# A change to a kernel

A Trainium2 kernel in Tile for eight cores. Each change is traced through the code before it is run; then its result is given, and at the end why.

## The inputs

From the reference program:

~~~python
kernel_name = 'mk_hybrid_d1_jaxref_r8_17b80a'
~~~

The reference program's inputs, by name, type and shape, before any split over the cores:

~~~text
L0_attn_a_x: bfloat16 [8, 256, 128]
L0_attn_a_norm_w: bfloat16 [128]
L0_attn_a_norm_b: bfloat16 [128]
L0_attn_a_W_in: bfloat16 [512, 128]
L0_attn_a_conv_w: bfloat16 [256, 4]
L0_attn_a_conv_b: bfloat16 [256]
L0_attn_a_W_dt: bfloat16 [256, 256]
L0_attn_a_b_dt: bfloat16 [256]
L0_attn_a_W_B: bfloat16 [16, 256]
L0_attn_a_W_C: bfloat16 [16, 256]
L0_attn_a_D: bfloat16 [256]
L0_attn_a_A_log: bfloat16 [256, 16]
L0_attn_a_W_out: bfloat16 [128, 256]
L0_attn_b_W_attn: bfloat16 [128, 384]
L0_attn_b_b_attn: bfloat16 [384]
L0_attn_b_W_proj: bfloat16 [128, 128]
L0_attn_b_b_proj: bfloat16 [128]
L0_ffn_Wr1: bfloat16 [128, 32]
L0_ffn_br1: bfloat16 [32]
L0_ffn_Wr2: bfloat16 [32, 8]
L0_ffn_br2: bfloat16 [8]
L0_ffn_Ws1: bfloat16 [128, 512]
L0_ffn_bs1: bfloat16 [512]
L0_ffn_Ws2: bfloat16 [512, 128]
L0_ffn_bs2: bfloat16 [128]
L0_ffn_We1: bfloat16 [8, 128, 512]
L0_ffn_be1: bfloat16 [8, 512]
L0_ffn_We2: bfloat16 [8, 512, 128]
L0_ffn_be2: bfloat16 [8, 128]
~~~

## The kernel

This version passes the check below.

~~~python
from concourse import bass, mybir
F32 = mybir.dt.float32
BF = mybir.dt.bfloat16
U32 = mybir.dt.uint32
AF = mybir.ActivationFunctionType
ALU = mybir.AluOpType
AX = mybir.AxisListType
EPS = 1e-5
NEG = -1.0e30
P = 128
NB = 2
def input_shard_spec():
    return {"L0_attn_a_x": (("core_a", "core_b", "hbm"), None, None)}
def kernel(tc, ins, outs):
    nc = tc.nc
    I = {k[3:]: v for k, v in ins.items()}
    out = outs[0]
    ctx = [
        tc.sbuf_pool(name="const", bufs=1),
        tc.sbuf_pool(name="work", bufs=2),
        tc.tile_pool(name="pss", bufs=8, space=bass.MemoryType.PSUM),
        tc.manual_schedule(engines={mybir.EngineType.Activation}),
    ]
    cp, wp, ps, _ = [c.__enter__() for c in ctx]
    def ct(shape, dt=BF, name=None):
        return cp.tile(shape, dt, name=name)
    def wt(shape, dt=BF, name=None, bufs=None):
        kw = {} if bufs is None else {"bufs": bufs}
        return wp.tile(shape, dt, name=name, tag=name, **kw)
    def sm(name):
        return ps.tile([P, 512], F32, name=name, tag="sm")
    mm = nc.tensor.matmul
    g = nc.gpsimd
    V = nc.vector
    S = nc.scalar
    flat = lambda ap: ap.rearrange("p a b -> p (a b)")
    def table(name):
        S.preload_act_table_set(name)
    EXPLN = "natural_log_exp_and_others"
    SILU = "silu_and_others"
    x_sb = ct([P, NB, P], name="x_sb")
    nc.sync.dma_start(out=x_sb[:], in_=I["attn_a_x"][0].rearrange("(b p) c -> p b c", p=P))
    w_in = ct([P, 4, P], name="w_in")
    nc.sync.dma_start(out=w_in[:], in_=I["attn_a_W_in"][:, :].rearrange("(m p) d -> p m d", p=P))
    w_dt = ct([P, 2, 256], name="w_dt")
    nc.sync.dma_start(out=w_dt[:], in_=I["attn_a_W_dt"][:, :].rearrange("(m p) d -> p m d", p=P))
    conv_w = ct([P, 2, 4], name="conv_w")
    S.dma_start(out=conv_w[:], in_=I["attn_a_conv_w"][:, :].rearrange("(m p) k -> p m k", p=P))
    a_log = ct([P, 2, 16], name="a_log")
    S.dma_start(out=a_log[:], in_=I["attn_a_A_log"][:, :].rearrange("(m p) n -> p m n", p=P))
    table(EXPLN)
    ones = ct([P, P], name="ones")
    V.memset(ones[:], 1.0)
    ident = ct([P, P], name="ident")
    g.affine_select(out=ident[:], in_=ones[:], compare_op=ALU.is_equal, fill=0.0, base=0,
                    pattern=[[-1, P]], channel_multiplier=1)
    def col2(key, name, eng):
        t = ct([P, 2], name=name)
        eng.dma_start(out=t[:], in_=I[key][:].rearrange("(m p) -> p m", p=P))
        return t
    nw = ct([P, 2], name="nw")
    g.dma_start(out=nw[:, 0:1], in_=I["attn_a_norm_w"][:].rearrange("(p o) -> p o", o=1))
    g.dma_start(out=nw[:, 1:2], in_=I["attn_a_norm_b"][:].rearrange("(p o) -> p o", o=1))
    conv_b = col2("attn_a_conv_b", "conv_b", g)
    b_dt = col2("attn_a_b_dt", "b_dt", g)
    Dv = col2("attn_a_D", "Dv", g)
    w_bc = ct([32, 256], name="w_bc")
    nc.sync.dma_start(out=w_bc[0:16, :], in_=I["attn_a_W_B"][:, :])
    nc.sync.dma_start(out=w_bc[16:32, :], in_=I["attn_a_W_C"][:, :])
    w_out = ct([P, 256], name="w_out")
    nc.sync.dma_start(out=w_out[:], in_=I["attn_a_W_out"][:, :])
    NW = 9 * 512 + 384 + 32
    wraw = ct([P, NW], name="wraw")
    wp0 = ct([P, NW], name="wp0")
    OA, OR = 9 * 512, 9 * 512 + 384
    nc.sync.dma_start(out=wraw[:, OR:OR + 32], in_=I["ffn_Wr1"][:, :])
    nc.sync.dma_start(out=wraw[:, 4096:4608], in_=I["ffn_Ws1"][:, :])
    for h in range(2):
        nc.sync.dma_start(out=wraw[:, h * 2048:h * 2048 + 2048].rearrange("c (e i) -> c e i", e=4),
                          in_=I["ffn_We1"][4 * h:4 * h + 4].rearrange("e c i -> c e i"))
    wr2 = ct([33, 8], name="wr2")
    nc.sync.dma_start(out=wr2[0:32, :], in_=I["ffn_Wr2"][:, :])
    nc.sync.dma_start(out=wr2[32:33, :], in_=I["ffn_br2"][:].rearrange("(o e) -> o e", o=1))
    w2 = ct([P, 9, 4, P], name="w2")
    nc.sync.dma_start(out=w2[:, 8], in_=I["ffn_Ws2"][:, :].rearrange("(m p) c -> p m c", p=P))
    for h in range(2):
        for e in range(4 * h, 4 * h + 4):
            nc.sync.dma_start(out=w2[:, e], in_=I["ffn_We2"][e].rearrange("(m p) c -> p m c", p=P))
    nc.sync.dma_start(out=wraw[:, OA:OA + 384], in_=I["attn_b_W_attn"][:, :])
    bias2 = ct([P, P], name="bias2")
    V.memset(bias2[:], 0.0)
    nc.sync.dma_start(out=bias2[0:8, :], in_=I["ffn_be2"][:, :])
    nc.sync.dma_start(out=bias2[8:9, :], in_=I["ffn_bs2"][:].rearrange("(o c) -> o c", o=1))
    w_pr = ct([P, P], name="w_pr")
    nc.sync.dma_start(out=w_pr[:], in_=I["attn_b_W_proj"][:, :])
    b_pr = ct([1, P], name="b_pr")
    nc.sync.dma_start(out=b_pr[:], in_=I["attn_b_b_proj"][:].rearrange("(o c) -> o c", o=1))
    ea = ct([P, 2, 16], name="ea")
    S.activation(out=ea[:], in_=a_log[:], func=AF.Exp)
    nega = ct([P, 2, 16], name="nega")
    g.tensor_scalar(out=nega[:], in0=ea[:], scalar1=-1.0, scalar2=0.0, op0=ALU.mult, op1=ALU.add)
    cwd = ct([P, 2, 4, P], name="cwd")
    wx = ct([P, 2, 4, P], name="wx")
    wz = ct([P, 2, P], name="wz")
    wo = ct([P, 2, P], name="wo")
    wdt = ct([P, 2, 256], name="wdt")
    wbc = ct([P, 2, 32], name="wbc")
    diagA = ct([P, 2, 16, P], name="diagA")
    diagD = ct([P, 2, P], name="diagD")
    def prep1():
        for i in range(2):
            V.tensor_tensor(out=cwd[:, i], in0=ident[:].unsqueeze(1).to_broadcast([P, 4, P]),
                            in1=conv_w[:, i].unsqueeze(2).to_broadcast([P, 4, P]), op=ALU.mult)
        for i in range(2):
            t = sm("pw")
            mm(t[:], lhsT=w_in[:, i, :], rhs=flat(cwd[:, i]), start=True, stop=True)
            V.tensor_copy(out=flat(wx[:, i]), in_=t[:])
        t = sm("pw")
        for i in range(2):
            mm(t[:, i * P:(i + 1) * P], lhsT=w_in[:, 2 + i, :], rhs=ident[:], start=True, stop=True)
        for kt in range(2):
            mm(t[:, 256 + kt * 32:288 + kt * 32], lhsT=w_bc[:, kt * P:kt * P + P], rhs=ident[0:32, 0:32], start=True, stop=True)
        V.tensor_copy(out=flat(wz[:]), in_=t[:, 0:256])
        V.tensor_copy(out=flat(wbc[:]), in_=t[:, 256:320])
        t = sm("pw")
        for kt in range(2):
            for mt in range(2):
                mm(t[:, kt * 256 + mt * P: kt * 256 + mt * P + P], lhsT=w_dt[:, mt, kt * P:kt * P + P], rhs=ident[:], start=True, stop=True)
        V.tensor_copy(out=flat(wdt[:]), in_=t[:])
    def prep_diagA(i, eng):
        for q in range(4):
            eng.tensor_tensor(out=diagA[:, i, 4 * q:4 * q + 4], in0=ident[:].unsqueeze(1).to_broadcast([P, 4, P]),
                              in1=nega[:, i, 4 * q:4 * q + 4].unsqueeze(2).to_broadcast([P, 4, P]), op=ALU.mult)
    def prep2():
        g.tensor_tensor(out=diagD[:], in0=ident[:].unsqueeze(1).to_broadcast([P, 2, P]),
                        in1=Dv[:].unsqueeze(2).to_broadcast([P, 2, P]), op=ALU.mult)
        t = sm("pw")
        for i in range(2):
            mm(t[:, i * P:(i + 1) * P], lhsT=w_out[:, i * P:(i + 1) * P], rhs=ident[:], start=True, stop=True)
        S.copy(out=flat(wo[:]), in_=t[:, 0:256])
    zeros = ct([P, P], name="zeros")
    maskq = ct([P, P], name="maskq")
    maskk = ct([P, P], name="maskk")
    sel4 = ct([P, 4, P], name="sel4")
    i4 = ct([P, 4], F32, name="i4")
    iota8 = ct([P, 8], F32, name="iota8")
    tmat = ct([P, P], name="tmat")
    def consts2():
        g.memset(zeros[:], 0.0)
        g.affine_select(out=maskq[:], in_=zeros[:], compare_op=ALU.is_ge, fill=NEG, base=0,
                        pattern=[[-1, P]], channel_multiplier=1)
        g.affine_select(out=maskk[:], in_=zeros[:], compare_op=ALU.is_ge, fill=NEG, base=0,
                        pattern=[[1, P]], channel_multiplier=-1)
        V.tensor_reduce(out=i4[:], in_=ident[:].rearrange("p (j r) -> p r j", j=4)[:, 0:4, :], op=ALU.add, axis=AX.X)
        g.tensor_copy(out=sel4[:], in_=i4[:].unsqueeze(2).to_broadcast([P, 4, P]))
        g.iota(iota8[:], pattern=[[1, 8]], base=0, channel_multiplier=0, allow_small_or_imprecise_dtypes=True)
        g.tensor_copy(out=tmat[:], in_=ident[:])
        g.memset(tmat[0:1, :], -1.0)
        g.memset(tmat[0:1, 0:1], 0.0)
        g.memset(q_pad[:], 0.0)
        g.memset(k_pad[:], 0.0)
        g.memset(mneg[:], 0.0)
        g.memset(wb[:], 0.0)
    def wprep(k):
        o = k * 512
        w = min(512, NW - o)
        t = sm("pwp")
        mm(t[:, 0:w], lhsT=tmat[:], rhs=wraw[:, o:o + w], start=True, stop=True)
        S.copy(out=wp0[:, o:o + w], in_=t[:, 0:w])
        if k < 8:
            src = I["ffn_be1"][k:k + 1, :]
        elif k == 8:
            src = I["ffn_bs1"][:].rearrange("(o i) -> o i", o=1)
        if k < 9:
            nc.sync.dma_start(out=wp0[0:1, o:o + w], in_=src)
        else:
            nc.sync.dma_start(out=wp0[0:1, OA:OA + 384], in_=I["attn_b_b_attn"][:].rearrange("(o c) -> o c", o=1))
            nc.sync.dma_start(out=wp0[0:1, OR:OR + 32], in_=I["ffn_br1"][:].rearrange("(o c) -> o c", o=1))
    xnT = ct([P, 3 + NB * P], name="xnT")
    V.memset(xnT[:, 0:3], 0.0)
    hlast = ct([P, 32], F32, name="hlast")
    q_pad = ct([P, 16, 32], name="q_pad")
    k_pad = ct([P, 16, 32], name="k_pad")
    mneg = ct([P, 4, 32], name="mneg")
    wb = ct([P, P], name="wb")
    v_aug = ct([P, NB, 16, 9], name="v_aug")
    V.memset(v_aug[:], 1.0)
    kT = ct([P, NB, 4, P], name="kT")
    onesr = ones[0:1, :]
    wall = ct([P, NB, 9], F32, name="wall")
    V.memset(wall[:], 1.0)
    hr = ct([33, NB, P], name="hr")
    V.memset(hr[32:33], 1.0)
    epsc = ct([P, 1], F32, name="epsc")
    V.memset(epsc[:], EPS)
    xns = [ct([P, P], name=f"xn{q}") for q in range(3)]
    for t in xns:
        V.memset(t[:, 0:1], 1.0)
    xn_next = [0]
    def stats(xin):
        st = wt([P, 6], F32, "st")
        V.bn_stats(out=st[:], in_=xin)
        mv = wt([P, 2], F32, "mv")
        V.bn_aggr(out=mv[:], in_=st[:])
        return mv
    def rsqrt(v):
        l = wt([P, 1], F32, "rsl", bufs=4)
        S.activation(out=l[:], in_=v, func=AF.Ln, bias=epsc[:])
        r = wt([P, 1], F32, "rsr", bufs=4)
        S.activation(out=r[:], in_=l[:], func=AF.Exp, scale=-0.5)
        return r
    def ln_T(xin):
        mv = stats(xin)
        r = rsqrt(mv[:, 1:2])
        xn = xns[xn_next[0] % 3]
        xn_next[0] += 1
        V.tensor_scalar(out=xn[:, 1:P], in0=xin[:, 1:P], scalar1=mv[:, 0:1], scalar2=r[:], op0=ALU.subtract, op1=ALU.mult)
        t = sm("pt")
        mm(t[:, 0:P], lhsT=xn[:], rhs=ident[:], start=True, stop=True)
        xT = wt([P, P], BF, "xT")
        S.copy(out=xT[:], in_=t[:, 0:P])
        return xT
    M = [dict() for _ in range(NB)]
    def mamba_ln(b):
        m = M[b]
        t0 = b * P
        xb = x_sb[:, b, :]
        mv = stats(xb)
        r1 = rsqrt(mv[:, 1:2])
        v1 = wt([P, 1], F32, "v1")
        V.tensor_scalar(out=v1[:], in0=mv[:, 1:2], scalar1=r1[:], scalar2=r1[:], op0=ALU.mult, op1=ALU.mult)
        r2 = rsqrt(v1[:])
        xc0 = wt([P, P], F32, "xc0")
        V.tensor_scalar(out=xc0[:], in0=xb, scalar1=mv[:, 0:1], scalar2=r1[:], op0=ALU.subtract, op1=ALU.mult)
        xn = wt([P, P], BF, "xn")
        V.tensor_scalar(out=xn[:], in0=xc0[:], scalar1=r2[:], scalar2=None, op0=ALU.mult)
        m["res"] = wt([P, P], F32, "res")
        g.tensor_tensor(out=m["res"][:], in0=xc0[:], in1=xb, op=ALU.add)
        t = sm("pt")
        mm(t[:, 0:P], lhsT=xn[:], rhs=ident[:], start=True, stop=True)
        V.tensor_scalar(out=xnT[:, 3 + t0:3 + t0 + P], in0=t[:, 0:P], scalar1=nw[:, 0:1], scalar2=nw[:, 1:2], op0=ALU.mult, op1=ALU.add)
    def mamba_in(b):
        m = M[b]
        t0 = b * P
        px = sm("px")
        for i in range(2):
            for k in range(4):
                mm(px[:, i * P:i * P + P], lhsT=wx[:, i, k, :], rhs=xnT[:, t0 + k:t0 + k + P], start=(k == 0), stop=(k == 3))
        for i in range(2):
            mm(px[:, 256 + i * P:256 + i * P + P], lhsT=wz[:, i, :], rhs=xnT[:, 3 + t0:3 + t0 + P], start=True, stop=True)
        xc = m["xc"] = wt([P, 2, P], BF, "xc")
        for i in range(2):
            S.activation(out=xc[:, i, :], in_=px[:, i * P:i * P + P], func=AF.Silu, bias=conv_b[:, i:i + 1])
        zs = m["zs"] = wt([P, 2, P], BF, "zs")
        S.activation(out=flat(zs[:]), in_=px[:, 256:512], func=AF.Silu)
    def mamba_dt(b):
        m = M[b]
        xc = m["xc"]
        pd = sm("pd")
        for mt in range(2):
            for kt in range(2):
                mm(pd[:, mt * P:mt * P + P], lhsT=wdt[:, kt, mt * P:mt * P + P], rhs=xc[:, kt, :], start=(kt == 0), stop=(kt == 1))
        pbt = sm("pbt")
        for kt in range(2):
            mm(pbt[:, 0:32], lhsT=xc[:, kt, :], rhs=wbc[:, kt, :], start=(kt == 0), stop=(kt == 1))
        uc = wt([P, 2, P], F32, "uc")
        for i in range(2):
            V.tensor_scalar(out=uc[:, i, :], in0=pd[:, i * P:i * P + P], scalar1=b_dt[:, i:i + 1], scalar2=40.0, op0=ALU.add, op1=ALU.min)
        bct = wt([P, 32], F32, "bct")
        V.tensor_copy(out=bct[:], in_=pbt[:, 0:32])
        eu = wt([P, 2, P], F32, "eu")
        S.activation(out=eu[:], in_=uc[:], func=AF.Exp)
        lu = wt([P, 2, P], F32, "lu")
        S.activation(out=lu[:], in_=eu[:], func=AF.Ln, bias=1.0)
        dt = m["dt"] = wt([P, 2, P], BF, "dt")
        for i in range(2):
            V.scalar_tensor_tensor(out=dt[:, i, :], in0=pd[:, i * P:i * P + P], scalar=b_dt[:, i:i + 1], in1=lu[:, i, :], op0=ALU.add, op1=ALU.max)
        dtx = wt([P, 2, P], BF, "dtx")
        V.tensor_tensor(out=dtx[:], in0=dt[:], in1=xc[:], op=ALU.mult)
        if b > 0:
            ad0 = wt([P, 2, 16], F32, "ad0")
            V.tensor_tensor(out=ad0[:], in0=nega[:], in1=dt[:, :, 0:1].to_broadcast([P, 2, 16]), op=ALU.mult)
            m["a0"] = wt([P, 2, 16], F32, "a0")
            S.activation(out=m["a0"][:], in_=ad0[:], func=AF.Exp)
        V.memset(dt[:, :, 0:1], 1.0e30)
        t = sm("pdt")
        for i in range(2):
            mm(t[:, i * P:i * P + P], lhsT=dtx[:, i, :], rhs=ident[:], start=True, stop=True)
        dxt = m["dxt"] = wt([P, 2, P], BF, "dxt")
        V.tensor_copy(out=flat(dxt[:]), in_=t[:, 0:256])
        m["dB"] = wt([P, 16, P], BF, "dB")
        m["dC"] = wt([P, 16, P], BF, "dC")
        for q in range(4):
            (V if b == 0 else g).tensor_tensor(out=m["dB"][:, 4 * q:4 * q + 4], in0=ident[:].unsqueeze(1).to_broadcast([P, 4, P]),
                            in1=bct[:, 4 * q:4 * q + 4].unsqueeze(2).to_broadcast([P, 4, P]), op=ALU.mult)
            g.tensor_tensor(out=m["dC"][:, 4 * q:4 * q + 4], in0=ident[:].unsqueeze(1).to_broadcast([P, 4, P]),
                            in1=bct[:, 16 + 4 * q:20 + 4 * q].unsqueeze(2).to_broadcast([P, 4, P]), op=ALU.mult)
        m["Cb"] = wt([P, 16, P], BF, "Cb")
        m["at"] = {}
    def mamba_exp(b, q, i):
        m = M[b]
        pa = sm("pa")
        for k in range(4):
            mm(pa[:, k * P:k * P + P], lhsT=diagA[:, i, 4 * q + k, :], rhs=m["dt"][:, i, :], start=True, stop=True)
        at = m["at"][(q, i)] = wt([P, 512], F32, "at", bufs=16)
        S.activation(out=at[:], in_=pa[:], func=AF.Exp)
    def mamba_cb(b, q):
        m = M[b]
        t = sm("pcb")
        mm(t[:], lhsT=ones[:], rhs=flat(m["dC"][:, 4 * q:4 * q + 4]), start=True, stop=True)
        S.copy(out=flat(m["Cb"][:, 4 * q:4 * q + 4]), in_=t[:])
    def mamba_scan(b, q, i):
        m = M[b]
        if "py" not in m:
            m["py"] = sm("py")
            if b > 0:
                m["a0h"] = wt([P, 2, 16], BF, "a0h")
        py = m["py"]
        pbx = sm("pbx")
        mm(pbx[:], lhsT=m["dxt"][:, i, :], rhs=flat(m["dB"][:, 4 * q:4 * q + 4]), start=True, stop=(b == 0))
        if b > 0:
            s = slice(4 * q, 4 * q + 4)
            g.tensor_tensor(out=m["a0h"][:, i, s], in0=m["a0"][:, i, s], in1=hlast[:].rearrange("p (i n) -> p i n", i=2)[:, i, s], op=ALU.mult)
            mm(pbx[:].rearrange("p (n t) -> p n t", n=4)[:, :, 0], lhsT=ident[:], rhs=m["a0h"][:, i, s], start=False, stop=True)
        h = wt([P, 4, P], BF, "h", bufs=4)
        V.tensor_tensor_scan(out=flat(h[:]), data0=m["at"][(q, i)][:], data1=pbx[:], initial=0.0, op0=ALU.mult, op1=ALU.add)
        if b + 1 < NB:
            g.tensor_copy(out=hlast[:, i * 16 + 4 * q:i * 16 + 4 * q + 4].unsqueeze(2), in_=h[:, :, P - 1:P])
        hc = wt([P, 4, P], BF, "hc", bufs=4)
        V.tensor_tensor(out=hc[:], in0=h[:], in1=m["Cb"][:, 4 * q:4 * q + 4], op=ALU.mult)
        m.setdefault("hc", {})[(q, i)] = hc
        if q == 3 and False:
            pass
    def mamba_y(b, q, i):
        m = M[b]
        py, hc = m["py"], m["hc"][(q, i)]
        for k in range(4):
            mm(py[:, i * P:i * P + P], lhsT=ident[:], rhs=hc[:, k, :], start=(q == 0 and k == 0), stop=False)
        if q == 3:
            mm(py[:, i * P:i * P + P], lhsT=diagD[:, i, :], rhs=m["xc"][:, i, :], start=False, stop=True)
    def mamba_out(b):
        m = M[b]
        yg = wt([P, 2, P], BF, "yg")
        V.tensor_tensor(out=flat(yg[:]), in0=m["py"][:, 0:256], in1=flat(m["zs"][:]), op=ALU.mult)
        po = sm("po")
        for i in range(2):
            mm(po[:, 0:P], lhsT=yg[:, i, :], rhs=wo[:, i, :], start=(i == 0), stop=(i == 1))
        x1 = wt([P, P], F32, "x1")
        V.tensor_tensor(out=x1[:], in0=po[:, 0:P], in1=m["res"][:], op=ALU.add)
        return x1
    def ffn_pre(b, xin):
        xT = ln_T(xin[:])
        t = sm("prt")
        mm(t[0:32, 0:P], lhsT=wp0[:, OR:OR + 32], rhs=xT[:], start=True, stop=True)
        V.tensor_scalar(out=hr[0:32, b, :], in0=t[0:32, 0:P], scalar1=0.0, scalar2=None, op0=ALU.max)
        mm(t[:, 256:264], lhsT=hr[:, b, :], rhs=wr2[:], start=True, stop=True)
        lg = wt([P, 8], F32, "lg")
        V.tensor_copy(out=lg[:], in_=t[:, 256:264])
        mx = wt([P, 8], F32, "mx")
        ix = wt([P, 8], U32, "ix")
        V.max_with_indices(out_max=mx[:], out_indices=ix[:], in_=lg[:])
        ixf = wt([P, 2], F32, "ixf")
        V.tensor_copy(out=ixf[:], in_=ix[:, 0:2])
        mn = wt([P, 1], F32, "mn")
        V.tensor_scalar(out=mn[:], in0=mx[:, 0:1], scalar1=-1.0, scalar2=None, op0=ALU.mult)
        ee = wt([P, 8], F32, "ee")
        ss = wt([P, 1], F32, "ss")
        S.activation(out=ee[:], in_=mx[:], func=AF.Exp, bias=mn[:], accum_out=ss[:])
        rs = wt([P, 1], F32, "rs")
        V.reciprocal(out=rs[:], in_=ss[:])
        dg = wt([P, 1], F32, "dg")
        V.scalar_tensor_tensor(out=dg[:], in0=ee[:, 1:2], scalar=1.0, in1=rs[:], op0=ALU.subtract, op1=ALU.mult)
        eg = wt([P, 1], F32, "eg")
        S.activation(out=eg[:], in_=dg[:], func=AF.Exp, scale=0.5)
        w12 = wt([P, 2], F32, "w12")
        e1 = wt([P, 1], F32, "e1")
        V.tensor_scalar(out=e1[:], in0=eg[:], scalar1=1.0, scalar2=None, op0=ALU.add)
        V.reciprocal(out=w12[:, 0:1], in_=e1[:])
        V.tensor_tensor(out=w12[:, 1:2], in0=w12[:, 0:1], in1=eg[:], op=ALU.mult)
        wv = wall[:, b, :]
        ta = wt([P, 8], F32, "ta")
        V.tensor_scalar(out=ta[:], in0=iota8[:], scalar1=ixf[:, 0:1], scalar2=w12[:, 0:1], op0=ALU.is_equal, op1=ALU.mult)
        tb = wt([P, 8], F32, "tb")
        V.tensor_scalar(out=tb[:], in0=iota8[:], scalar1=ixf[:, 1:2], scalar2=w12[:, 1:2], op0=ALU.is_equal, op1=ALU.mult)
        V.tensor_tensor(out=wv[:, 0:8], in0=ta[:], in1=tb[:], op=ALU.add)
        V.tensor_copy(out=wb[:, 0:9], in_=wv)
        t2 = sm("pwt")
        mm(t2[:, 0:P], lhsT=wb[:], rhs=ident[:], start=True, stop=True)
        wT = wt([P, P], BF, "wT")
        V.tensor_copy(out=wT[:], in_=t2[:, 0:P])
        return xT, wT, wv
    def ffn_main(b, xin, pre, name):
        xT, wT, wv = pre
        xo = xin
        order = list(range(8)) + [8]
        for k, e in enumerate(order):
            ph = sm("ph")
            for c in range(4):
                mm(ph[:, c * P:c * P + P], lhsT=wp0[:, e * 512 + c * P:e * 512 + c * P + P], rhs=xT[:], start=True, stop=True)
            hT = wt([P, 4, P], BF, "hT", bufs=4)
            S.activation(out=flat(hT[:]), in_=ph[:], func=AF.Silu)
            po = sm("pe")
            for c in range(4):
                mm(po[:, 0:P], lhsT=hT[:, c, :], rhs=w2[:, e, c, :], start=(c == 0), stop=(c == 3 and e != 8))
            if k == 8:
                xn = wt([P, P], F32, name)
            else:
                xn = wt([P, P], F32, "xa", bufs=4)
            if e == 8:
                mm(po[:, 0:P], lhsT=wT[:], rhs=bias2[:], start=False, stop=True)
                V.tensor_tensor(out=xn[:], in0=po[:, 0:P], in1=xo[:], op=ALU.add)
            else:
                V.scalar_tensor_tensor(out=xn[:], in0=po[:, 0:P], scalar=wv[:, e:e + 1], in1=xo[:], op0=ALU.mult, op1=ALU.add)
            xo = xn
        return xo
    def attn(b, xin):
        xT = ln_T(xin[:])
        pq = sm("pq")
        mm(pq[:, 0:384], lhsT=xT[:], rhs=wp0[:, OA:OA + 384], start=True, stop=True)
        S.mul(out=q_pad[:, :, 0:8], in_=pq[:, 0:128].rearrange("p (h d) -> p h d", h=16), mul=8.0 ** -0.5)
        V.tensor_copy(out=k_pad[:, :, 0:8], in_=pq[:, 128:256].rearrange("p (h d) -> p h d", h=16))
        S.copy(out=v_aug[:, b, :, 0:8], in_=pq[:, 256:384].rearrange("p (h d) -> p h d", h=16))
        qT = wt([P, 4, P], BF, "qT")
        for src, dst, cpy in ((q_pad, qT[:], V.tensor_copy), (k_pad, kT[:, b], S.copy)):
            t = sm("ptq")
            for gq in range(4):
                mm(t[:, gq * P:gq * P + P], lhsT=flat(src[:, gq * 4:gq * 4 + 4, :]), rhs=ident[:], start=True, stop=True)
            cpy(out=flat(dst), in_=t[:])
        mxs = []
        for kb in range(b + 1):
            m = wt([P, 4, 4], F32, f"m{kb}")
            for j in range(4):
                t = sm("psq")
                if kb == b:
                    mm(t[:].rearrange("p (a k) -> p a k", a=4), lhsT=ident[:], rhs=maskq[:].unsqueeze(1).to_broadcast([P, 4, P]), start=True, stop=False)
                for gq in range(4):
                    o = gq * P
                    mm(t[:, o:o + P], lhsT=qT[32 * j:32 * j + 32, gq, :], rhs=kT[32 * j:32 * j + 32, kb, gq, :], start=(kb != b), stop=(kb != b or gq == 3))
                V.tensor_reduce(out=m[:, j, :], in_=t[:].rearrange("p (g k) -> p g k", g=4), op=ALU.max, axis=AX.X)
            mxs.append(m)
        if b > 0:
            mt = wt([P, 4, 4], F32, "mt")
            V.tensor_tensor(out=mt[:], in0=mxs[0][:], in1=mxs[1][:], op=ALU.max)
        else:
            mt = mxs[0]
        V.tensor_scalar(out=mneg[:, :, 0:4], in0=mt[:], scalar1=-1.0, scalar2=None, op0=ALU.mult)
        t = sm("ptm")
        mm(t[:, 0:P], lhsT=flat(mneg[:]), rhs=ident[:], start=True, stop=True)
        mT = wt([P, P], BF, "mT")
        V.tensor_copy(out=mT[:], in_=t[:, 0:P])
        pts = []
        for kb in range(b + 1):
            pT = wt([P, 4, 4, P], BF, f"pT{kb}")
            for j in range(4):
                t = sm("pst")
                if kb == b:
                    mm(t[:].rearrange("p (a k) -> p a k", a=4), lhsT=ident[:], rhs=maskk[:].unsqueeze(1).to_broadcast([P, 4, P]), start=True, stop=False)
                for gq in range(4):
                    o = gq * P
                    mm(t[:, o:o + P], lhsT=kT[32 * j:32 * j + 32, kb, gq, :], rhs=qT[32 * j:32 * j + 32, gq, :], start=(kb != b), stop=False)
                    mm(t[:, o:o + P], lhsT=sel4[32 * j:32 * j + 32, gq, :], rhs=mT[32 * j:32 * j + 32, :], start=False, stop=(kb != b or gq == 3))
                S.activation(out=flat(pT[:, j]), in_=t[:], func=AF.Exp)
            pts.append(pT)
        pav = sm("pav")
        for j in range(4):
            for gq in range(4):
                hh = gq * 4 + j
                for kb in range(b + 1):
                    mm(pav[:, hh * 9:hh * 9 + 9], lhsT=pts[kb][:, j, gq, :], rhs=v_aug[:, kb, hh, :], start=(kb == 0), stop=(kb == b))
        pv = pav[:, 0:144].rearrange("p (h d) -> p h d", d=9)
        rc = wt([P, 16, 1], F32, "rc")
        V.reciprocal(out=rc[:], in_=pv[:, :, 8:9])
        ya = wt([P, 16, 8], BF, "ya")
        V.tensor_tensor(out=ya[:], in0=pv[:, :, 0:8], in1=rc[:].to_broadcast([P, 16, 8]), op=ALU.mult)
        t = sm("pty")
        mm(t[:, 0:P], lhsT=flat(ya[:]), rhs=ident[:], start=True, stop=True)
        yT = wt([P, P], BF, "yT")
        V.tensor_copy(out=yT[:], in_=t[:, 0:P])
        pp = sm("ppr")
        mm(pp[:, 0:P], lhsT=yT[:], rhs=w_pr[:], start=True, stop=False)
        mm(pp[:, 0:P], lhsT=onesr, rhs=b_pr[:], start=False, stop=True)
        x3 = wt([P, P], F32, "x3")
        V.tensor_tensor(out=x3[:], in0=pp[:, 0:P], in1=xin[:], op=ALU.add)
        return x3
    mine = ct([P, NB, P], name="mine")
    every = ct([P, 8, NB, P], name="every")
    mamba_ln(0)
    prep1()
    mamba_ln(1)
    prep_diagA(0, V)
    table(SILU)
    mamba_in(0)
    mamba_in(1)
    table(EXPLN)
    mamba_dt(0)
    prep_diagA(1, g)
    consts2()
    prep2()
    ex = lambda b, i, q: mamba_exp(b, q, i)
    for i in range(2):
        for q in range(4):
            mamba_exp(0, q, i)
            if i == 0:
                mamba_cb(0, q)
    mamba_dt(1)
    for i in range(2):
        for q in range(4):
            mamba_scan(0, q, i)
            mamba_y(0, q, i)
    for i in range(2):
        for q in range(4):
            mamba_exp(1, q, i)
            if i == 0:
                mamba_cb(1, q)
    for k in [9, 8, 0, 1, 2, 3, 4, 5, 6, 7]:
        wprep(k)
    x1 = mamba_out(0)
    pre = ffn_pre(0, x1)
    table(SILU)
    x2 = ffn_main(0, x1, pre, "x2")
    table(EXPLN)
    x3 = attn(0, x2)
    pre0 = ffn_pre(0, x3)
    for i in range(2):
        for q in range(4):
            mamba_scan(1, q, i)
            mamba_y(1, q, i)
    table(SILU)
    x40 = ffn_main(0, x3, pre0, "x4")
    V.tensor_copy(out=mine[:, 0, :], in_=x40[:])
    table(EXPLN)
    x1 = mamba_out(1)
    pre1 = ffn_pre(1, x1)
    table(SILU)
    x2 = ffn_main(1, x1, pre1, "x2")
    table(EXPLN)
    x3 = attn(1, x2)
    pre1 = ffn_pre(1, x3)
    table(SILU)
    x41 = ffn_main(1, x3, pre1, "x4")
    V.tensor_copy(out=mine[:, 1, :], in_=x41[:])
    ev = every[:].rearrange("p r b c -> p r (b c)")
    mi = mine[:].rearrange("p b c -> p (b c)")
    with tc.collective(replica_groups=[list(range(8))], shared_outs=[ev], sems=1) as cc:
        (recv,) = cc.sems
        cc.remote_dma_broadcast_einops(ev, mi, remote_sem=recv, repeat="R p f -> S p R f")
        cc.wait_inc(recv, 16, acquire=[ev])
    for b in range(NB):
        nc.sync.dma_start(out=out[:, b * P:b * P + P, :].rearrange("r p c -> p r c"), in_=every[:, :, b, :])
    for c in reversed(ctx):
        c.__exit__(None, None, None)
~~~

## The check

Each version is built for the chip and then run in the instruction-level simulator with its race detector on. The run must end, and the outputs must be finite and agree with the reference within bounds. A version can fail by a data race, a semaphore race, a deadlock, NaN or inf, wrong values, a read of memory that it has not written, or a refusal by the build. The simulator fills memory that was never written with NaN and refuses most reads of bytes that still belong to an earlier tile. Tile gives a tile its slot at its first write; tiles of one tag take their slots in the order in which the code first writes them, while other ready work may be reordered; a deadlock over slots is found when the kernel is built.

## Change 1, to the kernel above

~~~diff
--- before.py
+++ after.py
@@ -18,7 +18,7 @@
     ctx = [
         tc.sbuf_pool(name="const", bufs=1),
         tc.sbuf_pool(name="work", bufs=2),
-        tc.tile_pool(name="pss", bufs=8, space=bass.MemoryType.PSUM),
+        tc.tile_pool(name="pss", bufs=1, space=bass.MemoryType.PSUM),
         tc.manual_schedule(engines={mybir.EngineType.Activation}),
     ]
     cp, wp, ps, _ = [c.__enter__() for c in ctx]
@@ -28,7 +28,9 @@
         kw = {} if bufs is None else {"bufs": bufs}
         return wp.tile(shape, dt, name=name, tag=name, **kw)
     def sm(name):
-        return ps.tile([P, 512], F32, name=name, tag="sm")
+        return ps.tile([P, 512], F32, name=name, tag="sm", bufs=4)
+    def mb(name):
+        return ps.tile([P, 512], F32, name=name, tag="mb", bufs=3)
     mm = nc.tensor.matmul
     g = nc.gpsimd
     V = nc.vector
@@ -209,17 +211,6 @@
         r = wt([P, 1], F32, "rsr", bufs=4)
         S.activation(out=r[:], in_=l[:], func=AF.Exp, scale=-0.5)
         return r
-    def ln_T(xin):
-        mv = stats(xin)
-        r = rsqrt(mv[:, 1:2])
-        xn = xns[xn_next[0] % 3]
-        xn_next[0] += 1
-        V.tensor_scalar(out=xn[:, 1:P], in0=xin[:, 1:P], scalar1=mv[:, 0:1], scalar2=r[:], op0=ALU.subtract, op1=ALU.mult)
-        t = sm("pt")
-        mm(t[:, 0:P], lhsT=xn[:], rhs=ident[:], start=True, stop=True)
-        xT = wt([P, P], BF, "xT")
-        S.copy(out=xT[:], in_=t[:, 0:P])
-        return xT
     M = [dict() for _ in range(NB)]
     def mamba_ln(b):
         m = M[b]
@@ -242,7 +233,7 @@
     def mamba_in(b):
         m = M[b]
         t0 = b * P
-        px = sm("px")
+        px = mb("px")
         for i in range(2):
             for k in range(4):
                 mm(px[:, i * P:i * P + P], lhsT=wx[:, i, k, :], rhs=xnT[:, t0 + k:t0 + k + P], start=(k == 0), stop=(k == 3))
@@ -256,11 +247,11 @@
     def mamba_dt(b):
         m = M[b]
         xc = m["xc"]
-        pd = sm("pd")
+        pd = mb("pd")
         for mt in range(2):
             for kt in range(2):
                 mm(pd[:, mt * P:mt * P + P], lhsT=wdt[:, kt, mt * P:mt * P + P], rhs=xc[:, kt, :], start=(kt == 0), stop=(kt == 1))
-        pbt = sm("pbt")
+        pbt = mb("pbt")
         for kt in range(2):
             mm(pbt[:, 0:32], lhsT=xc[:, kt, :], rhs=wbc[:, kt, :], start=(kt == 0), stop=(kt == 1))
         uc = wt([P, 2, P], F32, "uc")
@@ -283,7 +274,7 @@
             m["a0"] = wt([P, 2, 16], F32, "a0")
             S.activation(out=m["a0"][:], in_=ad0[:], func=AF.Exp)
         V.memset(dt[:, :, 0:1], 1.0e30)
-        t = sm("pdt")
+        t = mb("pdt")
         for i in range(2):
             mm(t[:, i * P:i * P + P], lhsT=dtx[:, i, :], rhs=ident[:], start=True, stop=True)
         dxt = m["dxt"] = wt([P, 2, P], BF, "dxt")
@@ -299,38 +290,37 @@
         m["at"] = {}
     def mamba_exp(b, q, i):
         m = M[b]
-        pa = sm("pa")
+        pa = mb("pa")
         for k in range(4):
             mm(pa[:, k * P:k * P + P], lhsT=diagA[:, i, 4 * q + k, :], rhs=m["dt"][:, i, :], start=True, stop=True)
         at = m["at"][(q, i)] = wt([P, 512], F32, "at", bufs=16)
         S.activation(out=at[:], in_=pa[:], func=AF.Exp)
     def mamba_cb(b, q):
         m = M[b]
-        t = sm("pcb")
+        t = mb("pcb")
         mm(t[:], lhsT=ones[:], rhs=flat(m["dC"][:, 4 * q:4 * q + 4]), start=True, stop=True)
         S.copy(out=flat(m["Cb"][:, 4 * q:4 * q + 4]), in_=t[:])
-    def mamba_scan(b, q, i):
+    def mamba_bx(b, q, i):
         m = M[b]
         if "py" not in m:
-            m["py"] = sm("py")
+            m["py"] = ps.tile([P, 512], F32, name="py", tag="py", bufs=1)
+            m["pbx"], m["hc"] = {}, {}
             if b > 0:
                 m["a0h"] = wt([P, 2, 16], BF, "a0h")
-        py = m["py"]
-        pbx = sm("pbx")
+        pbx = m["pbx"][(q, i)] = mb("pbx")
         mm(pbx[:], lhsT=m["dxt"][:, i, :], rhs=flat(m["dB"][:, 4 * q:4 * q + 4]), start=True, stop=(b == 0))
         if b > 0:
             s = slice(4 * q, 4 * q + 4)
             g.tensor_tensor(out=m["a0h"][:, i, s], in0=m["a0"][:, i, s], in1=hlast[:].rearrange("p (i n) -> p i n", i=2)[:, i, s], op=ALU.mult)
             mm(pbx[:].rearrange("p (n t) -> p n t", n=4)[:, :, 0], lhsT=ident[:], rhs=m["a0h"][:, i, s], start=False, stop=True)
+    def mamba_scan(b, q, i):
+        m = M[b]
         h = wt([P, 4, P], BF, "h", bufs=4)
-        V.tensor_tensor_scan(out=flat(h[:]), data0=m["at"][(q, i)][:], data1=pbx[:], initial=0.0, op0=ALU.mult, op1=ALU.add)
+        V.tensor_tensor_scan(out=flat(h[:]), data0=m["at"][(q, i)][:], data1=m["pbx"][(q, i)][:], initial=0.0, op0=ALU.mult, op1=ALU.add)
         if b + 1 < NB:
             g.tensor_copy(out=hlast[:, i * 16 + 4 * q:i * 16 + 4 * q + 4].unsqueeze(2), in_=h[:, :, P - 1:P])
-        hc = wt([P, 4, P], BF, "hc", bufs=4)
+        hc = m["hc"][(q, i)] = wt([P, 4, P], BF, "hc", bufs=4)
         V.tensor_tensor(out=hc[:], in0=h[:], in1=m["Cb"][:, 4 * q:4 * q + 4], op=ALU.mult)
-        m.setdefault("hc", {})[(q, i)] = hc
-        if q == 3 and False:
-            pass
     def mamba_y(b, q, i):
         m = M[b]
         py, hc = m["py"], m["hc"][(q, i)]
@@ -348,73 +338,111 @@
         x1 = wt([P, P], F32, "x1")
         V.tensor_tensor(out=x1[:], in0=po[:, 0:P], in1=m["res"][:], op=ALU.add)
         return x1
-    def ffn_pre(b, xin):
-        xT = ln_T(xin[:])
+    def ln_a(xin):
+        mv = stats(xin[:])
+        return xin, mv, rsqrt(mv[:, 1:2])
+    def ln_b(st):
+        xin, mv, r = st
+        xn = xns[xn_next[0] % 3]
+        xn_next[0] += 1
+        V.tensor_scalar(out=xn[:, 1:P], in0=xin[:, 1:P], scalar1=mv[:, 0:1], scalar2=r[:], op0=ALU.subtract, op1=ALU.mult)
+        t = sm("pt")
+        mm(t[:, 0:P], lhsT=xn[:], rhs=ident[:], start=True, stop=True)
+        xT = wt([P, P], BF, "xT")
+        V.tensor_copy(out=xT[:], in_=t[:, 0:P])
+        return xT
+    def router(b, xT, R):
         t = sm("prt")
         mm(t[0:32, 0:P], lhsT=wp0[:, OR:OR + 32], rhs=xT[:], start=True, stop=True)
         V.tensor_scalar(out=hr[0:32, b, :], in0=t[0:32, 0:P], scalar1=0.0, scalar2=None, op0=ALU.max)
+        yield
         mm(t[:, 256:264], lhsT=hr[:, b, :], rhs=wr2[:], start=True, stop=True)
         lg = wt([P, 8], F32, "lg")
         V.tensor_copy(out=lg[:], in_=t[:, 256:264])
         mx = wt([P, 8], F32, "mx")
         ix = wt([P, 8], U32, "ix")
         V.max_with_indices(out_max=mx[:], out_indices=ix[:], in_=lg[:])
+        mn = wt([P, 1], F32, "mn")
+        V.tensor_scalar(out=mn[:], in0=mx[:, 0:1], scalar1=-0.5, scalar2=None, op0=ALU.mult)
+        yield
+        th = wt([P, 8], F32, "th")
+        S.activation(out=th[:], in_=mx[:], func=AF.Tanh, bias=mn[:], scale=0.5)
         ixf = wt([P, 2], F32, "ixf")
         V.tensor_copy(out=ixf[:], in_=ix[:, 0:2])
-        mn = wt([P, 1], F32, "mn")
-        V.tensor_scalar(out=mn[:], in0=mx[:, 0:1], scalar1=-1.0, scalar2=None, op0=ALU.mult)
+        de = wt([P, 8], F32, "de")
+        V.tensor_scalar(out=de[:], in0=th[:], scalar1=-1.0, scalar2=1.0, op0=ALU.mult, op1=ALU.add)
+        rd = wt([P, 8], F32, "rd")
+        V.reciprocal(out=rd[:], in_=de[:])
         ee = wt([P, 8], F32, "ee")
         ss = wt([P, 1], F32, "ss")
-        S.activation(out=ee[:], in_=mx[:], func=AF.Exp, bias=mn[:], accum_out=ss[:])
+        V.scalar_tensor_tensor(out=ee[:], in0=th[:], scalar=1.0, in1=rd[:], op0=ALU.add, op1=ALU.mult, accum_out=ss[:])
         rs = wt([P, 1], F32, "rs")
         V.reciprocal(out=rs[:], in_=ss[:])
         dg = wt([P, 1], F32, "dg")
         V.scalar_tensor_tensor(out=dg[:], in0=ee[:, 1:2], scalar=1.0, in1=rs[:], op0=ALU.subtract, op1=ALU.mult)
-        eg = wt([P, 1], F32, "eg")
-        S.activation(out=eg[:], in_=dg[:], func=AF.Exp, scale=0.5)
+        yield
+        tg = wt([P, 1], F32, "tg")
+        S.activation(out=tg[:], in_=dg[:], func=AF.Tanh, scale=-0.25)
         w12 = wt([P, 2], F32, "w12")
-        e1 = wt([P, 1], F32, "e1")
-        V.tensor_scalar(out=e1[:], in0=eg[:], scalar1=1.0, scalar2=None, op0=ALU.add)
-        V.reciprocal(out=w12[:, 0:1], in_=e1[:])
-        V.tensor_tensor(out=w12[:, 1:2], in0=w12[:, 0:1], in1=eg[:], op=ALU.mult)
+        V.tensor_scalar(out=w12[:, 0:1], in0=tg[:], scalar1=0.5, scalar2=0.5, op0=ALU.mult, op1=ALU.add)
+        V.tensor_scalar(out=w12[:, 1:2], in0=tg[:], scalar1=-0.5, scalar2=0.5, op0=ALU.mult, op1=ALU.add)
         wv = wall[:, b, :]
         ta = wt([P, 8], F32, "ta")
         V.tensor_scalar(out=ta[:], in0=iota8[:], scalar1=ixf[:, 0:1], scalar2=w12[:, 0:1], op0=ALU.is_equal, op1=ALU.mult)
         tb = wt([P, 8], F32, "tb")
         V.tensor_scalar(out=tb[:], in0=iota8[:], scalar1=ixf[:, 1:2], scalar2=w12[:, 1:2], op0=ALU.is_equal, op1=ALU.mult)
         V.tensor_tensor(out=wv[:, 0:8], in0=ta[:], in1=tb[:], op=ALU.add)
-        V.tensor_copy(out=wb[:, 0:9], in_=wv)
+        R["wv"] = wv
+        yield
+        g.tensor_copy(out=wb[:, 0:9], in_=wv)
+        yield
         t2 = sm("pwt")
         mm(t2[:, 0:P], lhsT=wb[:], rhs=ident[:], start=True, stop=True)
-        wT = wt([P, P], BF, "wT")
+        wT = R["wT"] = wt([P, P], BF, "wT")
         V.tensor_copy(out=wT[:], in_=t2[:, 0:P])
-        return xT, wT, wv
-    def ffn_main(b, xin, pre, name):
-        xT, wT, wv = pre
+    def ffn(b, st, name, R, last=False):
+        xin = st[0]
+        xT = ln_b(st)
+        yield
+        rt = router(b, xT, R)
+        order = list(range(9))
+        hT, po = {}, {}
         xo = xin
-        order = list(range(8)) + [8]
-        for k, e in enumerate(order):
-            ph = sm("ph")
-            for c in range(4):
-                mm(ph[:, c * P:c * P + P], lhsT=wp0[:, e * 512 + c * P:e * 512 + c * P + P], rhs=xT[:], start=True, stop=True)
-            hT = wt([P, 4, P], BF, "hT", bufs=4)
-            S.activation(out=flat(hT[:]), in_=ph[:], func=AF.Silu)
-            po = sm("pe")
-            for c in range(4):
-                mm(po[:, 0:P], lhsT=hT[:, c, :], rhs=w2[:, e, c, :], start=(c == 0), stop=(c == 3 and e != 8))
-            if k == 8:
-                xn = wt([P, P], F32, name)
-            else:
-                xn = wt([P, P], F32, "xa", bufs=4)
-            if e == 8:
-                mm(po[:, 0:P], lhsT=wT[:], rhs=bias2[:], start=False, stop=True)
-                V.tensor_tensor(out=xn[:], in0=po[:, 0:P], in1=xo[:], op=ALU.add)
-            else:
-                V.scalar_tensor_tensor(out=xn[:], in0=po[:, 0:P], scalar=wv[:, e:e + 1], in1=xo[:], op0=ALU.mult, op1=ALU.add)
-            xo = xn
-        return xo
-    def attn(b, xin):
-        xT = ln_T(xin[:])
+        for k in range(12):
+            if k < 9:
+                e = order[k]
+                ph = sm("ph")
+                for c in range(4):
+                    mm(ph[:, c * P:c * P + P], lhsT=wp0[:, e * 512 + c * P:e * 512 + c * P + P], rhs=xT[:], start=True, stop=True)
+                hT[k] = wt([P, 4, P], BF, "hT", bufs=6)
+                S.activation(out=flat(hT[k][:]), in_=ph[:], func=AF.Silu)
+            next(rt, None)
+            if k >= 2 and k - 2 < 9:
+                e = order[k - 2]
+                po[k - 2] = ps.tile([P, 512], F32, name="pe", tag="sm", bufs=4)
+                for c in range(4):
+                    mm(po[k - 2][:, 0:P], lhsT=hT[k - 2][:, c, :], rhs=w2[:, e, c, :], start=(c == 0), stop=(c == 3 and e != 8))
+                if e == 8:
+                    mm(po[k - 2][:, 0:P], lhsT=R["wT"][:], rhs=bias2[:], start=False, stop=True)
+            if k >= 3:
+                kk = k - 3
+                e = order[kk]
+                if kk == 8 and last:
+                    xn = mine[:, b, :]
+                else:
+                    xt = wt([P, P], F32, name if kk == 8 else "xa", bufs=2 if kk == 8 else 4)
+                    xn = xt[:]
+                if e == 8:
+                    V.tensor_tensor(out=xn, in0=po[kk][:, 0:P], in1=xo[:], op=ALU.add)
+                else:
+                    V.scalar_tensor_tensor(out=xn, in0=po[kk][:, 0:P], scalar=R["wv"][:, e:e + 1], in1=xo[:], op0=ALU.mult, op1=ALU.add)
+                xo = xn
+            yield
+        R["x"] = None if last else xt
+    def attn(b, st, R):
+        xin = st[0]
+        xT = ln_b(st)
+        yield
         pq = sm("pq")
         mm(pq[:, 0:384], lhsT=xT[:], rhs=wp0[:, OA:OA + 384], start=True, stop=True)
         S.mul(out=q_pad[:, :, 0:8], in_=pq[:, 0:128].rearrange("p (h d) -> p h d", h=16), mul=8.0 ** -0.5)
@@ -426,6 +454,7 @@
             for gq in range(4):
                 mm(t[:, gq * P:gq * P + P], lhsT=flat(src[:, gq * 4:gq * 4 + 4, :]), rhs=ident[:], start=True, stop=True)
             cpy(out=flat(dst), in_=t[:])
+            yield
         mxs = []
         for kb in range(b + 1):
             m = wt([P, 4, 4], F32, f"m{kb}")
@@ -437,6 +466,7 @@
                     o = gq * P
                     mm(t[:, o:o + P], lhsT=qT[32 * j:32 * j + 32, gq, :], rhs=kT[32 * j:32 * j + 32, kb, gq, :], start=(kb != b), stop=(kb != b or gq == 3))
                 V.tensor_reduce(out=m[:, j, :], in_=t[:].rearrange("p (g k) -> p g k", g=4), op=ALU.max, axis=AX.X)
+                yield
             mxs.append(m)
         if b > 0:
             mt = wt([P, 4, 4], F32, "mt")
@@ -448,6 +478,7 @@
         mm(t[:, 0:P], lhsT=flat(mneg[:]), rhs=ident[:], start=True, stop=True)
         mT = wt([P, P], BF, "mT")
         V.tensor_copy(out=mT[:], in_=t[:, 0:P])
+        yield
         pts = []
         for kb in range(b + 1):
             pT = wt([P, 4, 4, P], BF, f"pT{kb}")
@@ -460,6 +491,7 @@
                     mm(t[:, o:o + P], lhsT=kT[32 * j:32 * j + 32, kb, gq, :], rhs=qT[32 * j:32 * j + 32, gq, :], start=(kb != b), stop=False)
                     mm(t[:, o:o + P], lhsT=sel4[32 * j:32 * j + 32, gq, :], rhs=mT[32 * j:32 * j + 32, :], start=False, stop=(kb != b or gq == 3))
                 S.activation(out=flat(pT[:, j]), in_=t[:], func=AF.Exp)
+                yield
             pts.append(pT)
         pav = sm("pav")
         for j in range(4):
@@ -467,6 +499,7 @@
                 hh = gq * 4 + j
                 for kb in range(b + 1):
                     mm(pav[:, hh * 9:hh * 9 + 9], lhsT=pts[kb][:, j, gq, :], rhs=v_aug[:, kb, hh, :], start=(kb == 0), stop=(kb == b))
+        yield
         pv = pav[:, 0:144].rearrange("p (h d) -> p h d", d=9)
         rc = wt([P, 16, 1], F32, "rc")
         V.reciprocal(out=rc[:], in_=pv[:, :, 8:9])
@@ -474,6 +507,7 @@
         V.tensor_tensor(out=ya[:], in0=pv[:, :, 0:8], in1=rc[:].to_broadcast([P, 16, 8]), op=ALU.mult)
         t = sm("pty")
         mm(t[:, 0:P], lhsT=flat(ya[:]), rhs=ident[:], start=True, stop=True)
+        yield
         yT = wt([P, P], BF, "yT")
         V.tensor_copy(out=yT[:], in_=t[:, 0:P])
         pp = sm("ppr")
@@ -481,9 +515,33 @@
         mm(pp[:, 0:P], lhsT=onesr, rhs=b_pr[:], start=False, stop=True)
         x3 = wt([P, P], F32, "x3")
         V.tensor_tensor(out=x3[:], in0=pp[:, 0:P], in1=xin[:], op=ALU.add)
-        return x3
+        R["x"] = x3
     mine = ct([P, NB, P], name="mine")
     every = ct([P, 8, NB, P], name="every")
+    def run(*gens):
+        live = [list(p) for p in gens]
+        while live:
+            for p in list(live):
+                for _ in range(p[1]):
+                    try:
+                        next(p[0])
+                    except StopIteration:
+                        live.remove(p)
+                        break
+    chunks = [(i, q) for i in range(2) for q in range(4)]
+    def scan_thread(b, extra=None):
+        i, q = chunks[0]
+        mamba_bx(b, q, i)
+        for c, (i, q) in enumerate(chunks):
+            if c + 1 < 8:
+                mamba_bx(b, chunks[c + 1][1], chunks[c + 1][0])
+            if extra is not None:
+                extra(c)
+            mamba_scan(b, q, i)
+            if c > 0:
+                mamba_y(b, chunks[c - 1][1], chunks[c - 1][0])
+            yield
+        mamba_y(b, q, i)
     mamba_ln(0)
     prep1()
     mamba_ln(1)
@@ -496,49 +554,51 @@
     prep_diagA(1, g)
     consts2()
     prep2()
-    ex = lambda b, i, q: mamba_exp(b, q, i)
-    for i in range(2):
-        for q in range(4):
-            mamba_exp(0, q, i)
+    ms = tc.manual_schedule(engines={mybir.EngineType.PE, mybir.EngineType.DVE})
+    ms.__enter__()
+    def exps(b, c):
+        if c < 8:
+            i, q = chunks[c]
+            mamba_exp(b, q, i)
             if i == 0:
-                mamba_cb(0, q)
-    mamba_dt(1)
-    for i in range(2):
-        for q in range(4):
-            mamba_scan(0, q, i)
-            mamba_y(0, q, i)
-    for i in range(2):
-        for q in range(4):
-            mamba_exp(1, q, i)
-            if i == 0:
-                mamba_cb(1, q)
-    for k in [9, 8, 0, 1, 2, 3, 4, 5, 6, 7]:
-        wprep(k)
-    x1 = mamba_out(0)
-    pre = ffn_pre(0, x1)
+                mamba_cb(b, q)
+    exps(0, 0)
+    exps(0, 1)
+    wk = [9, 8, 0, 1, 2, 3, 4, 5, 6, 7]
+    def extra0(c):
+        exps(0, c + 2)
+        if c == 2:
+            mamba_dt(1)
+        if c >= 3:
+            wprep(wk[2 * (c - 3)])
+            wprep(wk[2 * (c - 3) + 1])
+    run((scan_thread(0, extra0), 1))
+    for c in range(8):
+        exps(1, c)
+    def threadA(R):
+        x1 = mamba_out(0)
+        st = ln_a(x1)
+        table(SILU)
+        yield
+        yield from ffn(0, st, "x2", R)
+        table(EXPLN)
+        st = ln_a(R["x"])
+        yield
+        yield from attn(0, st, R)
+    R0, R1 = {}, {}
+    run((threadA(R0), 3), (scan_thread(1), 1))
+    x1 = mamba_out(1)
+    st0 = ln_a(R0["x"])
+    st1 = ln_a(x1)
     table(SILU)
-    x2 = ffn_main(0, x1, pre, "x2")
+    run((ffn(1, st1, "x2", R1), 1), (ffn(0, st0, "x4", R0, last=True), 1))
     table(EXPLN)
-    x3 = attn(0, x2)
-    pre0 = ffn_pre(0, x3)
-    for i in range(2):
-        for q in range(4):
-            mamba_scan(1, q, i)
-            mamba_y(1, q, i)
+    st = ln_a(R1["x"])
+    run((attn(1, st, R1), 1))
+    st = ln_a(R1["x"])
     table(SILU)
-    x40 = ffn_main(0, x3, pre0, "x4")
-    V.tensor_copy(out=mine[:, 0, :], in_=x40[:])
-    table(EXPLN)
-    x1 = mamba_out(1)
-    pre1 = ffn_pre(1, x1)
-    table(SILU)
-    x2 = ffn_main(1, x1, pre1, "x2")
-    table(EXPLN)
-    x3 = attn(1, x2)
-    pre1 = ffn_pre(1, x3)
-    table(SILU)
-    x41 = ffn_main(1, x3, pre1, "x4")
-    V.tensor_copy(out=mine[:, 1, :], in_=x41[:])
+    run((ffn(1, st, "x4", R1, last=True), 1))
+    ms.__exit__(None, None, None)
     ev = every[:].rearrange("p r b c -> p r (b c)")
     mi = mine[:].rearrange("p b c -> p (b c)")
     with tc.collective(replica_groups=[list(range(8))], shared_outs=[ev], sems=1) as cc:
~~~

### Trace

1. The hunks in order.
- Pool "pss": default `bufs=1`. `sm` becomes tag "sm" with 4 banks and the new `mb` is tag "mb" with 3.
- `ln_T` is removed; `ln_a`/`ln_b` replace it later.
- `px`, `pd`, `pbt`, `pdt`, `pa`, `pcb` and `pbx` move to tag "mb". `py` gets its own tag with one bank.
- `mamba_scan` is split into `mamba_bx` (PE, Pool) and `mamba_scan` (DVE, Pool).
- `ffn_pre`/`ffn_main` become the generators `router` and `ffn`. Exp becomes Tanh, "hT" gets 6 buffers, and `wb` is written by Pool.
- `attn` becomes a generator with yields.
- `run`, `chunks` and `scan_thread` are new.
- The driver enters `tc.manual_schedule(engines={PE, DVE})` and interleaves the threads. The last `ffn` trip writes `mine` directly.

2. PSUM space. Each tile is [128, 512] fp32, 2048 bytes per partition, one bank. The tags take 4 + 3 + 1 = 8 banks, and the Trainium skill's PSUM page gives 8 per partition. It fits exactly, with no bank left to lend to any tag.

3. Does the single `py` bank block? The first `py` is first written by `mamba_y(0, 0, 0)` and last read in `mamba_out(0)`. In `run((threadA(R0), 3), (scan_thread(1), 1))`, `threadA` goes first and its first `next` emits `mamba_out(0)`. `mamba_y(1, ...)` comes later on PE, so the read that frees the bank has nothing from block 1 in front of it.

4. "mb" before the scan loop. `exps(0, 0)` and `exps(0, 1)` each make one `pa` and one `pcb`. Every one is read by a single Activation instruction that follows its matmuls, so three slots rotate freely. "at" has 16 buffers for 8 + 8 tiles, which covers both blocks.

5. `scan_thread(0, extra0)`, trip c = 0. Before the loop `mamba_bx` takes a slot for chunk 0; inside it `mamba_bx` for chunk 1 takes a second. `extra0(0)` calls `exps(0, 2)`: `pa` and then `pcb` pass through the third slot, freed by Activation's Exp and copy. Then `mamba_scan` of chunk 0 frees its `pbx`. Peak long-lived count is 2 plus one passing. Trip c = 1 is the same: chunks 1 and 2 held, `exps(0, 3)` passing through, then chunk 1 freed.

6. Trip c = 2. `mamba_bx` of chunk 3 precedes `extra`, so `pbx` of chunks 2 and 3 are held. `extra0(2)` runs `exps(0, 4)`: chunk 4 is (i=1, q=0), so there is one `pa` and no `pcb`, freed by Activation. Next is `if c == 2: mamba_dt(1)`. Its `pd = mb("pd")` is written by four matmuls and takes the third slot. Then `pbt = mb("pbt")` is written by `mm(pbt[:, 0:32], ...)` and asks for a fourth slot of a tag that has three.

7. Can any of the three holders be released before `pbt` is written?
- `pbx` of chunk 2: its only reader is `V.tensor_tensor_scan(... data1=m["pbx"][(q, i)][:] ...)` in `mamba_scan(b, q, i)`, emitted after `extra(c)` returns.
- `pbx` of chunk 3: its reader is the scan of trip 3, later still.
- `pd`: read by the two `uc` instructions, and again by `V.scalar_tensor_tensor(out=dt[:, i, :], in0=pd[:, i * P:i * P + P], ...)`. That last read comes after `V.tensor_copy(out=bct[:], in_=pbt[:, 0:32])`.

8. Could DVE run the chunk 2 scan ahead of that copy? Its inputs are ready: `at` of chunk 2 came from `exps(0, 2)`, and its `pbx` from trip 1. With DVE left to the scheduler the scan could be hoisted and free a slot. But `ms = tc.manual_schedule(engines={mybir.EngineType.PE, mybir.EngineType.DVE})` is entered before `exps(0, 0)`, so DVE follows the written order here: `uc`, `uc`, `bct` copy, `dt`, ..., and only after them the scan of chunk 2. PE follows its order too, so `pbt`'s matmul waits for a slot at the head of PE.

9. The cycle. PE's `pbt` matmul waits for a free "mb" slot. Every slot is freed only by a DVE instruction behind the `bct` copy, and the `bct` copy waits for the `pbt` matmul. Activation cannot break it: Exp and Ln on `uc` can finish, but the `dt` instruction that uses `lu` is behind the copy on DVE. In the passing code `pd`, `pbt` and `pbx` shared 8 slots, `mamba_dt(1)` stood before all of block 0's `pbx` tiles, and DVE was not under manual order.

10. Do the "sm" tiles block in the paired `ffn` threads? In a trip, `ph` is freed by Silu. `pe` of k-2 is written before the DVE read of `pe` k-3, but that read does not depend on the newer `pe`, so DVE can proceed. `prt` lives from trip 0 to the `lg` copy in trip 1, and two threads hold two of four. No cycle appears.

11. Router values. exp(z) = (1 + tanh(z/2)) / (1 - tanh(z/2)), with bias -0.5·max and scale 0.5; `de` lies between 1 and 2, so no division by zero. The weights 0.5 ± 0.5·tanh(-dg/4) equal the two-way softmax of the old code. `R["wv"]` is set at trip 3 before `kk = 0` uses it; `R["wT"]` is set at trip 5, before its use at trip 10.

12. `wb` is one constant tile. In `run((ffn(1, ...), 1), (ffn(0, ...), 1))` both routers advance in lockstep: trip 4 of block 1 writes `wb`, trip 4 of block 0 overwrites it, and trip 5 of block 1 then reads block 0's weights into its `wT`. This alters only the `bias2` term of block 1. How far depends on `ffn_be2`, whose values are not printed. It is a second fault, possibly small.

13. Ranking. The "mb" shortage of step 9 is met when slots are given out, before any value exists, and holds whatever order the unpinned engines take: four live tiles against three slots, with PE and DVE order fixed. The `wb` overwrite would be seen only if the build succeeded. The forecast is a slot deadlock at `mamba_dt(1)` inside trip 2 of the block 0 scan.

Verdict before the run: it deadlocks (chance of passing: 6 in 100).

### Result

The version deadlocked.

~~~text
concourse.bass_interp.DeadlockException: Deadlock detected!
Tile pbt_452 (needed by I-453, InstMatmult from kernel.py::256) is waiting for a slot of tag 'mb' of pool 'pss' (bufs=3); all of that tag's slots are held by pbx_417, pbx_438, pd_447.
If the tiles on a line above must be live at the same time, raise bufs= for their tag or give some of them another tag.
Core 0, ins I-454, InstMatmult from kernel.py::256 deadlocked waiting for instruction I-453, InstMatmult from kernel.py::256 to start in instruction I-454
Core 0, ins I-459, InstTensorCopy from kernel.py::261 deadlocked waiting for instruction I-454, InstMatmult from kernel.py::256 to complete in instruction I-459
Core 0, ins I-465, InstTensorScalarPtr from kernel.py::268 deadlocked waiting for instruction I-459, InstTensorCopy from kernel.py::261 to start in instruction I-465
Core 0, ins I-466, InstTensorScalarPtr from kernel.py::268 deadlocked waiting for instruction I-465, InstTensorScalarPtr from kernel.py::268 to start in instruction I-466
Core 0, ins I-468, InstTensorTensor from kernel.py::270 deadlocked waiting for instruction I-466, InstTensorScalarPtr from kernel.py::268 to complete in instruction I-468
Core 0, ins I-468, InstTensorTensor from kernel.py::270 deadlocked waiting for instruction I-465, InstTensorScalarPtr from kernel.py::268 to complete in instruction I-468
Core 0, ins I-470, InstTensorTensor from kernel.py::273 deadlocked waiting for instruction I-466, InstTensorScalarPtr from kernel.py::268 to complete in instruction I-470
Core 0, ins I-470, InstTensorTensor from kernel.py::273 deadlocked waiting for instruction I-465, InstTensorScalarPtr from kernel.py::268 to complete in instruction I-470
Core 0, ins I-470, InstTensorTensor from kernel.py::273 deadlocked waiting for instruction I-468, InstTensorTensor from kernel.py::270 to start in instruction I-470
Core 0, ins I-472, InstActivation from kernel.py
~~~

## Trying a fix

Steps 6 to 9 found it: pbt_452, written by I-453, asks for tag 'mb' while pbx_417, pbx_438 and pd_447 hold all 3 slots. A repair can put `pbt` outside 'mb'; the idle "sm" banks serve. Step 12's `wb` overwrite is mended too, by removing one yield.

~~~diff
--- before.py
+++ after.py
@@ -252,5 +252,5 @@
             for kt in range(2):
                 mm(pd[:, mt * P:mt * P + P], lhsT=wdt[:, kt, mt * P:mt * P + P], rhs=xc[:, kt, :], start=(kt == 0), stop=(kt == 1))
-        pbt = mb("pbt")
+        pbt = sm("pbt")
         for kt in range(2):
             mm(pbt[:, 0:32], lhsT=xc[:, kt, :], rhs=wbc[:, kt, :], start=(kt == 0), stop=(kt == 1))
@@ -396,5 +396,4 @@
         yield
         g.tensor_copy(out=wb[:, 0:9], in_=wv)
-        yield
         t2 = sm("pwt")
         mm(t2[:, 0:P], lhsT=wb[:], rhs=ident[:], start=True, stop=True)
~~~

With `pbt` in "sm", `pd` is the third 'mb' tile; its last reader precedes `dtx`, so `pdt` can take its slot. PSUM stays at 8 banks. Each router now reads `wb` before the other writes it. `pwt` moves to trip 4, where at most two `pe` tiles of earlier trips are held, beside one passing `ph`. Hidden risks remain in the Tanh router, its `accum_out` and the interleaving, but no further cycle appears. Chance of passing: 80 in 100.

The patched version passed the check.

The run confirms that `pbt` in "sm" removes the shortage without a new deadlock; the patched version was not run on a chip. Moving `pbt` is one repair, not the only one: with `mamba_dt(1)` called after the scan of trip 2, only the `pbx` of chunk 3 would be held beside `pd` and `pbt`, which by count fits three slots. No run tested that. The patch cures the fault for the check and keeps the interleaving. It gives up the yield between the `wb` copy and `pwt`; a `wb` slice per block would keep it. No run tested the `wb` hunk alone, so neither its need nor the size of the overwrite is proven.

## Why change 1 failed

The rule, from the message and the code: under a fixed engine order, a tag needs a slot for the tile about to be written and one for each earlier tile whose last reader can run only after that first write. A reader that is merely written later, on an engine that does not wait for the new tile, can still free its slot. Eight shared slots and the earlier place of `mamba_dt(1)` protected these lines before. The second rule, from the code alone: where interleaved generators write the same slice of a shared constant tile, it must be read before the other writes it; running the blocks' `ffn_pre` one after another ensured that.

On a chip. The build stops while the instructions are being ordered, so no program exists and nothing reaches a chip.

The trace in hindsight. The forecast was right, and by the real cause: steps 6 to 9 decided it. The last clause of step 3 is too wide: `mamba_dt(1)`, which is block 1, stands before that read on DVE, though none of it needs the second `py`. Steps 8 and 9 lean on how `manual_schedule` keeps written order, which no printed line defines; the result fits it, since the `dt` instruction waits for the `bct` copy to start although it reads nothing of `bct`. The `wb` overwrite of step 12 was not reached in the failing run, and the patched version no longer has it, so its size stays open. The failing result left steps 10 and 11 untested. The patched version, which keeps the paired `ffn` threads and the Tanh form, passed, which fits both; it also keeps `accum_out=ss[:]`, an operand the trace did not examine.

To carry over. When a shared PSUM tag is split into smaller ones and engines are put under manual order, count at each call inside the loop the tiles whose last reader must wait, by engine order or by data, for the new tile's first write, add the new tile itself, and compare with that tag's `bufs`. When threads are interleaved, look also for a constant tile that both write.
